# Pacing and completion semaphores of the large-table row gathers: a rotation of three semaphores replaces the per-group, per-parity ones

A Trainium2 kernel in raw Bass, reviewed for correctness before it was run.

## The reference

~~~python
import numpy as np
import jax
import jax.numpy as jnp
def _softmax(x, axis=-1):
    return jax.nn.softmax(x, axis=axis)
def _gelu(x):
    return jax.nn.gelu(x, approximate=True)
def _silu(x):
    return jax.nn.silu(x)
def _sigmoid(x):
    return jax.nn.sigmoid(x)
def _layernorm(x, axis=-1, eps=1e-05):
    m = jnp.mean(x, axis=axis, keepdims=True)
    v = jnp.var(x, axis=axis, keepdims=True)
    return (x - m) / jnp.sqrt(v + eps)
def _scatter_add(tgt, idx, src, axis=0):
    return tgt.at[idx].add(src)
def _segment_sum(src, seg, n):
    return jax.ops.segment_sum(src, seg, n)
kernel_name = 'mk_dlrm_tower_d1_rec_r8_8823ed'
def setup_inputs(seed: int=0):
    np.random.seed(seed)
    _w = jnp.asarray
    def _rec_inputs():
        import jax
        import jax.numpy as jnp
        _tk = jax.random.key(seed)
        dense_ctx = jax.random.normal(jax.random.fold_in(_tk, 190), (2048, 16), jnp.float32)
        ids = jnp.stack([jax.random.randint(jax.random.fold_in(_tk, 200 + f), (2048,), 0, v, jnp.int32) for f, v in enumerate([12500, 1000, 1250, 1000, 1000, 12500, 1250, 125000, 125000, 12500, 12500, 1000, 1250, 125000, 1250, 125000, 1250, 125000, 1000, 1250, 1250, 1250, 1250, 1000, 1000, 1250, 12500, 125000, 12500, 125000, 125000, 125000])], axis=1)
        tbl_0 = 0.05 * jax.random.normal(jax.random.fold_in(_tk, 500 + 0), (12500, 16), jnp.float32)
        tbl_1 = 0.05 * jax.random.normal(jax.random.fold_in(_tk, 500 + 1), (1000, 16), jnp.float32)
        tbl_2 = 0.05 * jax.random.normal(jax.random.fold_in(_tk, 500 + 2), (1250, 16), jnp.float32)
        tbl_3 = 0.05 * jax.random.normal(jax.random.fold_in(_tk, 500 + 3), (1000, 16), jnp.float32)
        tbl_4 = 0.05 * jax.random.normal(jax.random.fold_in(_tk, 500 + 4), (1000, 16), jnp.float32)
        tbl_5 = 0.05 * jax.random.normal(jax.random.fold_in(_tk, 500 + 5), (12500, 16), jnp.float32)
        tbl_6 = 0.05 * jax.random.normal(jax.random.fold_in(_tk, 500 + 6), (1250, 16), jnp.float32)
        tbl_7 = 0.05 * jax.random.normal(jax.random.fold_in(_tk, 500 + 7), (125000, 16), jnp.float32)
        tbl_8 = 0.05 * jax.random.normal(jax.random.fold_in(_tk, 500 + 8), (125000, 16), jnp.float32)
        tbl_9 = 0.05 * jax.random.normal(jax.random.fold_in(_tk, 500 + 9), (12500, 16), jnp.float32)
        tbl_10 = 0.05 * jax.random.normal(jax.random.fold_in(_tk, 500 + 10), (12500, 16), jnp.float32)
        tbl_11 = 0.05 * jax.random.normal(jax.random.fold_in(_tk, 500 + 11), (1000, 16), jnp.float32)
        tbl_12 = 0.05 * jax.random.normal(jax.random.fold_in(_tk, 500 + 12), (1250, 16), jnp.float32)
        tbl_13 = 0.05 * jax.random.normal(jax.random.fold_in(_tk, 500 + 13), (125000, 16), jnp.float32)
        tbl_14 = 0.05 * jax.random.normal(jax.random.fold_in(_tk, 500 + 14), (1250, 16), jnp.float32)
        tbl_15 = 0.05 * jax.random.normal(jax.random.fold_in(_tk, 500 + 15), (125000, 16), jnp.float32)
        tbl_16 = 0.05 * jax.random.normal(jax.random.fold_in(_tk, 500 + 16), (1250, 16), jnp.float32)
        tbl_17 = 0.05 * jax.random.normal(jax.random.fold_in(_tk, 500 + 17), (125000, 16), jnp.float32)
        tbl_18 = 0.05 * jax.random.normal(jax.random.fold_in(_tk, 500 + 18), (1000, 16), jnp.float32)
        tbl_19 = 0.05 * jax.random.normal(jax.random.fold_in(_tk, 500 + 19), (1250, 16), jnp.float32)
        tbl_20 = 0.05 * jax.random.normal(jax.random.fold_in(_tk, 500 + 20), (1250, 16), jnp.float32)
        tbl_21 = 0.05 * jax.random.normal(jax.random.fold_in(_tk, 500 + 21), (1250, 16), jnp.float32)
        tbl_22 = 0.05 * jax.random.normal(jax.random.fold_in(_tk, 500 + 22), (1250, 16), jnp.float32)
        tbl_23 = 0.05 * jax.random.normal(jax.random.fold_in(_tk, 500 + 23), (1000, 16), jnp.float32)
        tbl_24 = 0.05 * jax.random.normal(jax.random.fold_in(_tk, 500 + 24), (1000, 16), jnp.float32)
        tbl_25 = 0.05 * jax.random.normal(jax.random.fold_in(_tk, 500 + 25), (1250, 16), jnp.float32)
        tbl_26 = 0.05 * jax.random.normal(jax.random.fold_in(_tk, 500 + 26), (12500, 16), jnp.float32)
        tbl_27 = 0.05 * jax.random.normal(jax.random.fold_in(_tk, 500 + 27), (125000, 16), jnp.float32)
        tbl_28 = 0.05 * jax.random.normal(jax.random.fold_in(_tk, 500 + 28), (12500, 16), jnp.float32)
        tbl_29 = 0.05 * jax.random.normal(jax.random.fold_in(_tk, 500 + 29), (125000, 16), jnp.float32)
        tbl_30 = 0.05 * jax.random.normal(jax.random.fold_in(_tk, 500 + 30), (125000, 16), jnp.float32)
        tbl_31 = 0.05 * jax.random.normal(jax.random.fold_in(_tk, 500 + 31), (125000, 16), jnp.float32)
        _rk = jax.random.fold_in(_tk, 7)
        W_top1 = 0.0441942 * jax.random.normal(jax.random.fold_in(_tk, 801), (512, 512), jnp.float32)
        W_top2 = 0.0441942 * jax.random.normal(jax.random.fold_in(_tk, 802), (512, 256), jnp.float32)
        W_top3 = 0.0625 * jax.random.normal(jax.random.fold_in(_tk, 803), (256, 1), jnp.float32)
        b_top1 = jnp.zeros((512,), jnp.float32)
        b_top2 = jnp.zeros((256,), jnp.float32)
        return (dense_ctx, ids, tbl_0, tbl_1, tbl_2, tbl_3, tbl_4, tbl_5, tbl_6, tbl_7, tbl_8, tbl_9, tbl_10, tbl_11, tbl_12, tbl_13, tbl_14, tbl_15, tbl_16, tbl_17, tbl_18, tbl_19, tbl_20, tbl_21, tbl_22, tbl_23, tbl_24, tbl_25, tbl_26, tbl_27, tbl_28, tbl_29, tbl_30, tbl_31, W_top1, b_top1, W_top2, b_top2, W_top3)
    dense_ctx, ids, tbl_0, tbl_1, tbl_2, tbl_3, tbl_4, tbl_5, tbl_6, tbl_7, tbl_8, tbl_9, tbl_10, tbl_11, tbl_12, tbl_13, tbl_14, tbl_15, tbl_16, tbl_17, tbl_18, tbl_19, tbl_20, tbl_21, tbl_22, tbl_23, tbl_24, tbl_25, tbl_26, tbl_27, tbl_28, tbl_29, tbl_30, tbl_31, W_top1, b_top1, W_top2, b_top2, W_top3 = _rec_inputs()
    def _L0_rec_setup():
        import jax, jax.numpy as jnp
        import numpy as np
        def _pair_indices(num_fields: int):
            row, col = ([], [])
            for i in range(num_fields - 1):
                for j in range(i + 1, num_fields):
                    row.append(i)
                    col.append(j)
            return (np.asarray(row, dtype=np.int32), np.asarray(col, dtype=np.int32))
        key = jax.random.key(seed)
        B, F, D = (2048, 32, 16)
        x = jax.random.normal(key, (B, F, D), dtype=jnp.float32)
        return {'x': x}
    _L0_rec_all = _L0_rec_setup()
    _L0_rec_in = {k: v for k, v in _L0_rec_all.items() if k in ()}
    del _L0_rec_all
    return {'dense_ctx': dense_ctx, 'ids': ids, 'tbl_0': tbl_0, 'tbl_1': tbl_1, 'tbl_2': tbl_2, 'tbl_3': tbl_3, 'tbl_4': tbl_4, 'tbl_5': tbl_5, 'tbl_6': tbl_6, 'tbl_7': tbl_7, 'tbl_8': tbl_8, 'tbl_9': tbl_9, 'tbl_10': tbl_10, 'tbl_11': tbl_11, 'tbl_12': tbl_12, 'tbl_13': tbl_13, 'tbl_14': tbl_14, 'tbl_15': tbl_15, 'tbl_16': tbl_16, 'tbl_17': tbl_17, 'tbl_18': tbl_18, 'tbl_19': tbl_19, 'tbl_20': tbl_20, 'tbl_21': tbl_21, 'tbl_22': tbl_22, 'tbl_23': tbl_23, 'tbl_24': tbl_24, 'tbl_25': tbl_25, 'tbl_26': tbl_26, 'tbl_27': tbl_27, 'tbl_28': tbl_28, 'tbl_29': tbl_29, 'tbl_30': tbl_30, 'tbl_31': tbl_31, 'W_top1': W_top1, 'b_top1': b_top1, 'W_top2': W_top2, 'b_top2': b_top2, 'W_top3': W_top3}
def reference(dense_ctx, ids, tbl_0, tbl_1, tbl_2, tbl_3, tbl_4, tbl_5, tbl_6, tbl_7, tbl_8, tbl_9, tbl_10, tbl_11, tbl_12, tbl_13, tbl_14, tbl_15, tbl_16, tbl_17, tbl_18, tbl_19, tbl_20, tbl_21, tbl_22, tbl_23, tbl_24, tbl_25, tbl_26, tbl_27, tbl_28, tbl_29, tbl_30, tbl_31, W_top1, b_top1, W_top2, b_top2, W_top3):
    import jax
    import jax.numpy as jnp
    def _L0_rec_ref(x):
        import jax, jax.numpy as jnp
        import numpy as np
        def _pair_indices(num_fields: int):
            row, col = ([], [])
            for i in range(num_fields - 1):
                for j in range(i + 1, num_fields):
                    row.append(i)
                    col.append(j)
            return (np.asarray(row, dtype=np.int32), np.asarray(col, dtype=np.int32))
        num_fields = x.shape[1]
        row, col = _pair_indices(num_fields)
        return jnp.sum(x[:, row, :] * x[:, col, :], axis=2)
    e = jnp.stack([tbl_0[ids[:, 0]], tbl_1[ids[:, 1]], tbl_2[ids[:, 2]], tbl_3[ids[:, 3]], tbl_4[ids[:, 4]], tbl_5[ids[:, 5]], tbl_6[ids[:, 6]], tbl_7[ids[:, 7]], tbl_8[ids[:, 8]], tbl_9[ids[:, 9]], tbl_10[ids[:, 10]], tbl_11[ids[:, 11]], tbl_12[ids[:, 12]], tbl_13[ids[:, 13]], tbl_14[ids[:, 14]], tbl_15[ids[:, 15]], tbl_16[ids[:, 16]], tbl_17[ids[:, 17]], tbl_18[ids[:, 18]], tbl_19[ids[:, 19]], tbl_20[ids[:, 20]], tbl_21[ids[:, 21]], tbl_22[ids[:, 22]], tbl_23[ids[:, 23]], tbl_24[ids[:, 24]], tbl_25[ids[:, 25]], tbl_26[ids[:, 26]], tbl_27[ids[:, 27]], tbl_28[ids[:, 28]], tbl_29[ids[:, 29]], tbl_30[ids[:, 30]], tbl_31[ids[:, 31]]], axis=1)
    z = _L0_rec_ref(e)
    z = z.reshape(z.shape[0], -1)
    h = jnp.concatenate([z, dense_ctx], axis=1)
    h = jnp.maximum(h @ W_top1 + b_top1, 0.0)
    h = jnp.maximum(h @ W_top2 + b_top2, 0.0)
    y = h @ W_top3
    return y
_drawn_inputs = setup_inputs
def setup_inputs(seed=0):
    import zlib
    import numpy as np
    out = dict(_drawn_inputs(seed))
    spreads = {'b_top1': (0.0, 0.1), 'b_top2': (0.0, 0.1)}
    factors = {'tbl_0': 5.13,
     'tbl_1': 4.794,
     'tbl_2': 4.543,
     'tbl_3': 4.594,
     'tbl_4': 3.864,
     'tbl_5': 4.949,
     'tbl_6': 4.526,
     'tbl_7': 4.033,
     'tbl_8': 4.548,
     'tbl_9': 4.489,
     'tbl_10': 4.592,
     'tbl_11': 4.315,
     'tbl_12': 4.014,
     'tbl_13': 4.257,
     'tbl_14': 4.562,
     'tbl_15': 4.513,
     'tbl_16': 4.159,
     'tbl_17': 4.793,
     'tbl_18': 4.109,
     'tbl_19': 4.501,
     'tbl_20': 4.148,
     'tbl_21': 4.351,
     'tbl_22': 4.544,
     'tbl_23': 4.689,
     'tbl_24': 4.824,
     'tbl_25': 4.17,
     'tbl_26': 4.571,
     'tbl_27': 4.422,
     'tbl_28': 4.644,
     'tbl_29': 4.452,
     'tbl_30': 4.512,
     'tbl_31': 5.047}
    for name, (base, spread) in spreads.items():
        noise = np.random.default_rng([zlib.crc32(name.encode()), seed]).standard_normal(out[name].shape)
        drawn = base * np.exp(spread * noise) if base else spread * noise
        out[name] = jnp.asarray(drawn.astype(out[name].dtype))
    for name, factor in factors.items():
        out[name] = (out[name] * factor).astype(out[name].dtype)
    return out
~~~

## The kernel before

This version passed the check below.

Parts that the change does not touch are left out, as marked.

~~~python
from contextlib import ExitStack
import concourse.bass as bass
from concourse import mybir
P = 128
B, F, D = 2048, 32, 16
N_DENSE, H1, H2 = 16, 512, 256
N_PAIRS = F * (F - 1) // 2
TILES = B // P
CHUNKS = (N_PAIRS + N_DENSE) // P
LAST = N_PAIRS - (CHUNKS - 1) * P
F32 = mybir.dt.float32
BF16 = mybir.dt.bfloat16
F16 = mybir.dt.float16
I32 = mybir.dt.int32
ALU = mybir.AluOpType
ACT = mybir.ActivationFunctionType
AX = mybir.AxisListType
VOCABS = [12500, 1000, 1250, 1000, 1000, 12500, 1250, 125000, 125000, 12500, 12500, 1000, 1250, 125000, 1250, 125000,
          1250, 125000, 1000, 1250, 1250, 1250, 1250, 1000, 1000, 1250, 12500, 125000, 12500, 125000, 125000, 125000]
SMALL = [f for f in range(F) if VOCABS[f] == 1250] + [f for f in range(F) if VOCABS[f] == 1000]
LARGE = [f for f in range(F) if f not in SMALL]
FIELDS = SMALL + LARGE
S = len(SMALL)
TENS = sum(VOCABS[f] == 1250 for f in SMALL)
EIGHTS = S - TENS
ROWS = 125
CANDS = [VOCABS[f] // ROWS for f in SMALL]
CAND_AT = [sum(CANDS[:i]) for i in range(S + 1)]
N_CANDS = CAND_AT[S]
SLOTS = max(CANDS)
FAR = -2.0 ** 126
ROUNDS = [(0, 3), (3, 3), (6, 2), (8, 2), (10, 4), (14, 3)]
PARTS = 3
SUB = 16
EVEN = ROWS // 16 * 16
STRETCHES = [(0, 9), (9, 8)]
TURNED = 4
GROUPS = [7, 5, 3]
GROUP_AT = [S + sum(GROUPS[:g]) for g in range(len(GROUPS) + 1)]
RUN = 5
SHIFTS = (S - 1) // 2
CIRCLES = [(GROUPS[0] - 1) // 2, (GROUPS[1] - 1) // 2, 0]
SMALL_PLACE = SHIFTS
PLACES = [SHIFTS + GROUP_AT[g] + sum(CIRCLES[:g + 1]) for g in range(len(GROUPS))]
N_PLACES = SHIFTS + F + sum(CIRCLES)
PAIR_AT = [0, S * SHIFTS]
for g_, n_ in enumerate(GROUPS):
    PAIR_AT.append(PAIR_AT[-1] + n_ * GROUP_AT[g_])
    PAIR_AT.append(PAIR_AT[-1] + n_ * (n_ - 1) // 2)
TURN_SUMS = 3
SUM_AT = TURN_SUMS * P
N_SUMS = N_PAIRS - SUM_AT
LAST_PIECES = [(1, 0, 3), (1, 3, 2), (2, 0, 1), (2, 1, 1), (2, 2, 1)]
def mlp_input_rows():
    rows = []
    def pair(i, j):
        a, b = sorted((FIELDS[i], FIELDS[j]))
        rows.append(a * (2 * F - a - 1) // 2 + b - a - 1)
    for k in range(SHIFTS, 0, -1):
        for i in range(S):
            pair(i, (i - k) % S)
    for a, n, circle in zip(GROUP_AT, GROUPS, CIRCLES):
        for j in range(a, a + n):
            for i in range(a):
                pair(j, i)
        if circle:
            for k in range(circle, 0, -1):
                for i in range(n):
                    pair(a + i, a + (i - k) % n)
        else:
            for k in range(1, n):
                for i in range(n - k):
                    pair(a + i, a + i + k)
    assert sorted(rows) == list(range(N_PAIRS))
    return rows + list(range(N_PAIRS, N_PAIRS + N_DENSE))
def runs_of(fields):
    runs = []
    for pos, f in enumerate(fields):
        if runs and runs[-1][1] + runs[-1][2] == f:
            runs[-1][2] += 1
        else:
            runs.append([pos, f, 1])
    return runs
def dlrm_tower(nc, dense, ids, small_ids, ids_dram, tables, w1, b1, w2, b2, w3, out):
    with ExitStack() as ctx:
        def sb(name, shape, dt=F32):
            return ctx.enter_context(nc.sbuf_tensor(name, shape, dt))
        def sem(name):
            return ctx.enter_context(nc.semaphore(name))
        emb = sb("emb", [P, TILES, N_PLACES * D])
        idx = sb("idx", [P, TILES, F], I32)
        tab = sb("tab", [ROWS, N_CANDS * D])
        parts = sb("parts", [ROWS, PARTS, N_CANDS * D], BF16)
# ... lines 94 to 113 left out
        far_eight = sb("far_eight", [P, EIGHTS * D * CANDS[TENS]], BF16)
        tenth = sb("tenth", [P, TILES, F], I32)
        of_ten = sb("of_ten", [P, TILES, F])
        of_eight = sb("of_eight", [P, TILES, F], I32)
        mask = sb("mask", [P, TILES, S * SLOTS], BF16)
        named_ten = sb("named_ten", [P, B], BF16)
        named_eight = sb("named_eight", [P, B], BF16)
# ... lines 121 to 130 left out
        b2_sb = sb("b2_sb", [P, H2 // P])
        ident = sb("ident", [P, P])
        ident_bf = sb("ident_bf", [P, P], BF16)
        bank = ctx.enter_context(nc.psum_tensor("bank", [P, 8, 512], F32))
        Z_BANK, E_BANK, H1_BANK, H2_BANK, LOOK_BANK = 0, 2, 3, 5, 6
        Y_COL = 2 * P
        END_H1_BANK, END_H2_BANK = (3, 4, 6, 7), (5, 0)
        CAND_BANK, CAND_COL = 3, 400
        WAKE_BANK, WAKES = 5, 12
        TURN_BANK = [(6, 7), (3, 4), (5, 3), (4, 5)]
        first_ids_loaded = sem("first_ids_loaded")
        ids_loaded = sem("ids_loaded")
        flat_loaded = sem("flat_loaded")
        w_loaded = sem("w_loaded")
        dense_loaded = [sem(f"dense_loaded{i}") for i in range(2)]
        ident_zeroed = sem("ident_zeroed")
        ident_ready = sem("ident_ready")
        ident_bf_ready = sem("ident_bf_ready")
        iotas_made = sem("iotas_made")
        ones_made = sem("ones_made")
        consts_made = sem("consts_made")
        row_steps = sem("row_steps")
        others_steps = sem("others_steps")
        groups_steps = sem("groups_steps")
        groups_stored = sem("groups_stored")
        gids_loaded = [sem(f"gids_loaded{i}") for i in range(2)]
        cand_steps = sem("cand_steps")
        masks_made = sem("masks_made")
        awake = sem("awake")
        mask_turned = sem("mask_turned")
        named_made = sem("named_made")
        tab_loaded = [sem(f"tab_loaded{i}") for i in range(len(ROUNDS))]
        tab_copied = sem("tab_copied")
        first_rest = sem("first_rest")
        second_part = sem("second_part")
        parts_made = sem("parts_made")
        first_onehot = sem("first_onehot")
        distance_made = sem("distance_made")
        onehot_made = sem("onehot_made")
        looked = sem("looked")
        picked = sem("picked")
        wrapped = sem("wrapped")
        landed = [[sem(f"landed{g}_{i}") for i in range(2)] for g in range(len(GROUPS))]
        last_landed = [sem(f"last_landed{i}") for i in range(len(LAST_PIECES))]
        e_copied = sem("e_copied")
        made = sem("made")
        last_made = sem("last_made")
        summed = sem("summed")
        z_summed = sem("z_summed")
        z_copied = sem("z_copied")
        h1_ready = sem("h1_ready")
        h1_done = sem("h1_done")
        h1_end = sem("h1_end")
        h2_ready = sem("h2_ready")
        h2_done = sem("h2_done")
        h2_end = sem("h2_end")
        y_ready = sem("y_ready")
        y_copied = sem("y_copied")
        stored = sem("stored")
        dense_v = dense.rearrange("(t p) m -> p t m", p=P)
        scratch = ids_dram[0:1, :, :].rearrange("k f b -> (k f b)")
        def cols_of(r):
            first, n = ROUNDS[r]
            return slice(CAND_AT[first] * D, CAND_AT[first + n] * D)
        def width_of(r):
            first, n = ROUNDS[r]
            return (CAND_AT[first + n] - CAND_AT[first]) * D
        def emb_at(t, place, n):
            return emb[:, bass.ds(t, 1), place * D:(place + n) * D]
        def strided(a, dims):
            return bass.AP(tensor=a.tensor, offset=a.offset, ap=[a.ap[0]] + dims)
        SMALL_STEP, GROUP0_STEP, CIRCLE0_STEP, GROUP1_STEP, CIRCLE1_STEP, BANK_STEP, LAST_STEP = range(7)
        GROUP_STEPS = [GROUP0_STEP, GROUP1_STEP, BANK_STEP]
        STEPS = 7
        COPIES = 3
        LAST_TILE = TILES - 1
        def steps_done(t, step):
            return STEPS * t + step + 1
        def copies_done(t, copy):
            return COPIES * t + copy + 1
        def chunks_done(t, c):
            return CHUNKS * t + c + 1
        SUMS = 2
        def sums_done(t, k):
            return SUMS * t + k + 1
        def rounds_done(t, r):
            return len(ROUNDS) * t + r + 1
        def stretches_done(t, k):
            return len(STRETCHES) * (t - 1) + k + 1
        block = ctx.enter_context(nc.Block())
        def load_tables(eng, r, skip=0, count=None):
            first, n = ROUNDS[r]
            for i in range(first + skip, first + (count or n)):
                rows = tables[SMALL[i]].rearrange("(p x) d -> p (x d)", x=CANDS[i])
                at = slice(CAND_AT[i] * D, CAND_AT[i + 1] * D)
                eng.dma_start(tab[0:EVEN, at], rows[0:EVEN, :]).then_inc(tab_loaded[r], 16)
                eng.dma_start(tab[EVEN:ROWS, at], rows[EVEN:ROWS, :]).then_inc(tab_loaded[r], 16)
        @block.sync
        def _(sp):
            sp.dma_start(ids_flat[:], small_ids.rearrange("f (p n) -> p f n", n=SUB)).then_inc(flat_loaded, 16)
            load_tables(sp, 0)
            def load_gids(t):
                sp.dma_start(gids[:, t % 2, :], scratch[t * S * P:(t + 1) * S * P].rearrange("(o x) -> o x", o=1)
                             .to_broadcast([P, S * P])).then_inc(gids_loaded[t % 2], 16)
            def load_dense(t):
                sp.dma_start(z_last[:, t % 2, N_SUMS:N_SUMS + N_DENSE], dense_v[:, t, :]
                             ).then_inc(dense_loaded[t % 2], 16)
            sp.wait_ge(groups_steps, 4)
            sp.dma_start(scratch.rearrange("(p x) -> p x", p=P), groups_f16[:].rearrange("p f n -> p (f n)")
                         ).then_inc(groups_stored, 16)
            load_tables(sp, 2)
            load_tables(sp, 4, 0, 2)
            sp.wait_ge(groups_stored, 16)
            load_gids(0)
            load_tables(sp, 4, 2)
            load_tables(sp, 5)
            load_gids(1)
            load_dense(0)
            load_dense(1)
            sp.dma_start(w1_sb[:], w1.rearrange("(c p) n -> p c n", p=P)).then_inc(w_loaded, 16)
            sp.dma_start(w2_sb[:], w2.rearrange("(c p) n -> p c n", p=P)).then_inc(w_loaded, 16)
            sp.dma_start(w3_sb[:], w3).then_inc(w_loaded, 16)
            sp.dma_start(b1_sb[:], b1).then_inc(w_loaded, 16)
            sp.dma_start(b2_sb[:], b2).then_inc(w_loaded, 16)
            sp.wait_ge(first_onehot, 1)
            load_gids(2)
            for t in range(2, TILES):
                if t + 1 < TILES:
                    sp.wait_ge(distance_made, stretches_done(t - 1, len(STRETCHES) - 1))
                    load_gids(t + 1)
                sp.wait_ge(summed, chunks_done(t - 2, CHUNKS - 1))
                load_dense(t)
            out_row = out.rearrange("b o -> o b")
            sp.wait_ge(y_copied, TILES)
            sp.dma_start(out_row[:, 0:LAST_TILE * P], y[:, 0:LAST_TILE * P]).then_inc(stored, 16)
            sp.wait_ge(y_copied, TILES + 1)
            sp.dma_start(out_row[:, LAST_TILE * P:B], y[:, LAST_TILE * P:B]).then_inc(stored, 16)
            sp.wait_ge(stored, 32)
        @block.gpsimd
        def _(pool):
            nc.gpsimd.iota(row_int[:], pattern=[[1, 1]], base=0, channel_multiplier=1).then_inc(iotas_made, 1)
            nc.gpsimd.iota(cand_int[:], pattern=[[1, SLOTS]], base=0, channel_multiplier=0).then_inc(iotas_made, 1)
            nc.gpsimd.iota(field_int[:], pattern=[[1, TENS], [0, SLOTS]], base=0, channel_multiplier=0
                           ).then_inc(iotas_made, 1)
            nc.gpsimd.iota(place_int[:], pattern=[[1, TENS * SLOTS]], base=0, channel_multiplier=0
                           ).then_inc(iotas_made, 1)
            nc.gpsimd.memset(ident[:], 0.0).then_inc(ident_zeroed, 1)
            pool.wait_ge(ident_zeroed, 1)
            nc.gpsimd.affine_select(out=ident[:], in_=ident[:], compare_op=ALU.not_equal, fill=1.0, base=0,
                                    pattern=[[-1, P]], channel_multiplier=1).then_inc(ident_ready, 1)
            pool.wait_ge(first_ids_loaded, 16)
            for t in range(TILES):
                if t == 1:
                    pool.wait_ge(ids_loaded, 16)
                for g, n in enumerate(GROUPS):
                    if t >= 2:
                        pool.wait_ge(made, steps_done(t - 2, GROUP_STEPS[g]))
                    for i in range(n):
                        f = FIELDS[GROUP_AT[g] + i]
                        at = (PLACES[g] + i) * D
                        done = landed[g][t % 2]
                        if t == LAST_TILE:
                            for k, (group, first, count) in enumerate(LAST_PIECES):
                                if group == g and first <= i < first + count:
                                    done = last_landed[k]
                        nc.gpsimd.indirect_dma_start(
                            emb[:, t, at:at + D], None, tables[f],
                            bass.IndirectOffsetOnAxis(ap=idx[:, t, f:f + 1], axis=0)
                        ).then_inc(done, 16)
                        place = GROUP_AT[g] + i - S
                        if t < LAST_TILE and place % RUN == RUN - 1:
                            pool.wait_ge(done, 16 * (t // 2 * n + i + 1))
        @block.vector
        def _(dve):
            nc.vector.memset(one[:], 1.0).then_inc(ones_made, 1)
            nc.vector.memset(y[:, 0:1], 0.0).then_inc(y_copied, 1)
            nc.vector.memset(y[:, 1:2], 0.0).then_inc(h1_done, 2)
            dve.wait_ge(iotas_made, 4)
            nc.vector.tensor_copy(row[:], row_int[:]).then_inc(row_steps, 1)
            nc.vector.tensor_scalar(minus_row[:], row_int[:], -1.0, None, ALU.mult).then_inc(consts_made, 1)
            nc.vector.tensor_copy(bank[:, CAND_BANK, CAND_COL:CAND_COL + SLOTS], cand_int[:]).then_inc(consts_made, 1)
            nc.vector.tensor_scalar(row_ten_int[:], row_int[:], 6554, None, ALU.mult).then_inc(row_steps, 1)
            dve.wait_ge(row_steps, 2)
            nc.vector.tensor_scalar(row_ten_int[:], row_ten_int[:], 16, None, ALU.logical_shift_right
                                    ).then_inc(row_steps, 1)
            dve.wait_ge(row_steps, 3)
            nc.vector.tensor_copy(row_ten[:], row_ten_int[:]).then_inc(row_steps, 1)
            dve.wait_ge(row_steps, 4)
            nc.vector.tensor_scalar(same_field[:], field_int[:].rearrange("p f c -> p (f c)"), row_ten[:], FAR,
                                    ALU.is_equal, ALU.mult).then_inc(others_steps, 1)
            nc.vector.tensor_scalar(same_place[:], place_int[:], row[:], -FAR, ALU.is_equal, ALU.mult
                                    ).then_inc(others_steps, 1)
            dve.wait_ge(others_steps, 2)
            nc.vector.tensor_tensor(others[:], same_field[:], same_place[:], ALU.add).then_inc(others_steps, 1)
            dve.wait_ge(others_steps, 3)
            for far, fields, n in ((far_ten, TENS, SLOTS), (far_eight, EIGHTS, CANDS[TENS])):
                nc.vector.tensor_copy(far[:].rearrange("p (f d c) -> p f d c", d=D, c=n),
                                      strided(others[:], [[SLOTS, fields], [0, D], [1, n]])).then_inc(others_steps, 1)
            dve.wait_ge(ident_ready, 1)
            nc.vector.tensor_copy(ident_bf[:], ident[:]).then_inc(ident_bf_ready, 1)
            dve.wait_ge(flat_loaded, 16)
            nc.vector.tensor_scalar(groups_int[:, 0:TENS, :], ids_flat[:, 0:TENS, :], 6554, None, ALU.mult
                                    ).then_inc(groups_steps, 1)
            nc.vector.tensor_scalar(groups_int[:, TENS:S, :], ids_flat[:, TENS:S, :], 3, None,
                                    ALU.logical_shift_right).then_inc(groups_steps, 1)
            dve.wait_ge(groups_steps, 2)
            nc.vector.tensor_scalar(groups_int[:, 0:TENS, :], groups_int[:, 0:TENS, :], 16, None,
                                    ALU.logical_shift_right).then_inc(groups_steps, 1)
            dve.wait_ge(groups_steps, 3)
            nc.vector.tensor_copy(groups_f16[:], groups_int[:]).then_inc(groups_steps, 1)
            def candidates(first, end, steps):
                tiles = slice(first, end)
                nc.vector.tensor_scalar(tenth[:, tiles, :], idx[:, tiles, :], 6554, None, ALU.mult
                                        ).then_inc(cand_steps, 1)
# ... lines 345 to 353 left out
                for at0, fields, cand in ((0, SMALL[0:TENS], of_ten), (TENS, SMALL[TENS:S], of_eight)):
                    for pos, f, count in runs_of(fields):
                        at = (at0 + pos) * SLOTS
                        c = cand[:, tiles, f:f + count]
                        number = bank[:, CAND_BANK, CAND_COL:CAND_COL + SLOTS]
                        nc.vector.tensor_tensor(
                            mask[:, tiles, at:at + count * SLOTS].rearrange("p t (f c) -> p t f c", c=SLOTS),
                            strided(c, [c.ap[1], c.ap[2], [0, SLOTS]]),
                            strided(number, [[0, end - first], [0, count], [1, SLOTS]]), ALU.is_equal
                        ).then_inc(masks_made, 1)
            dve.wait_ge(first_ids_loaded, 16)
# ... lines 365 to 384 left out
                nc.vector.tensor_reduce(
                    emb_at(t, SMALL_PLACE + first, n).rearrange("p a x -> p (a x)"),
                    bank[:, from_bank, 0:width_of(r)].rearrange("p (x c) -> p x c", c=CANDS[first]),
                    AX.X, ALU.max).then_inc(picked, 1)
            def small_products(t, after=True):
                dve.wait_ge(e_copied, copies_done(t, 0))
                dve.wait_ge(wrapped, t + 1)
                if after:
                    dve.wait_ge(summed, chunks_done(t - 1, 1))
                nc.vector.tensor_tensor(
                    prod[:, 0:PAIR_AT[1] * D].rearrange("p (k x) -> p k x", k=SHIFTS),
                    strided(bank[:, E_BANK, 0:S * D], [[0, SHIFTS], [1, S * D]]),
                    strided(emb_at(t, 0, SHIFTS + S), [[D, SHIFTS], [1, S * D]]), ALU.mult).then_inc(made, 1)
            def group_with_before(t, g, first, n):
                a = GROUP_AT[g]
                at = PAIR_AT[1 + 2 * g] + first * a
                return nc.vector.tensor_tensor(
                    prod[:, at * D:(at + n * a) * D].rearrange("p (j i d) -> p j i d", j=n, d=D),
                    strided(emb_at(t, PLACES[g] + first, n), [[D, n], [0, a], [1, D]]),
                    strided(bank[:, E_BANK, 0:a * D], [[0, n], [D, a], [1, D]]), ALU.mult)
            def circle(t, g):
                a, n, k = GROUP_AT[g], GROUPS[g], CIRCLES[g]
                at = PAIR_AT[2 + 2 * g]
                return nc.vector.tensor_tensor(
                    prod[:, at * D:(at + k * n) * D].rearrange("p (k x) -> p k x", k=k),
                    strided(bank[:, E_BANK, a * D:(a + n) * D], [[0, k], [1, n * D]]),
                    strided(emb_at(t, PLACES[g] - k, k + n), [[D, k], [1, n * D]]), ALU.mult)
            def last_group_inside(t):
                g = len(GROUPS) - 1
                at = PAIR_AT[2 + 2 * g]
                for k in range(1, GROUPS[g]):
                    n = GROUPS[g] - k
                    last = nc.vector.tensor_tensor(
                        prod[:, at * D:(at + n) * D],
                        strided(emb_at(t, PLACES[g], n), [[1, n * D]]),
                        strided(emb_at(t, PLACES[g] + k, n), [[1, n * D]]), ALU.mult)
                    at += n
                return last
            def sum_pairs(t, place, first, end):
                nc.vector.tensor_reduce(z_last[:, place, first - SUM_AT:end - SUM_AT],
                                        prod[:, first * D:end * D].rearrange("p (a d) -> p a d", d=D),
                                        AX.X, ALU.add).then_inc(z_summed, 1)
            def window(t, place, lands, before=1, look=True, last=False):
                small_products(t, before > 0)
                if before == 0:
                    candidates(TURNED, TILES, 3)
                if look:
                    pick(t + 1, 0)
                    pick(t + 1, 1)
                dve.wait_ge(landed[0][place], lands * 16 * GROUPS[0])
                group_with_before(t, 0, 0, GROUPS[0]).then_inc(made, 1)
                if look:
                    pick(t + 1, 2)
                    pick(t + 1, 3)
                dve.wait_ge(e_copied, copies_done(t, 1))
                if before > 0:
                    dve.wait_ge(summed, chunks_done(t - 1, TURN_SUMS - 1))
                    dve.wait_ge(z_summed, sums_done(t - 1, 1))
                circle(t, 0).then_inc(made, 1)
                if last:
                    return
                dve.wait_ge(landed[1][place], lands * 16 * GROUPS[1])
                group_with_before(t, 1, 0, GROUPS[1]).then_inc(made, 1)
                if look:
                    pick(t + 1, 4)
                    pick(t + 1, 5)
                dve.wait_ge(e_copied, copies_done(t, 2))
                circle(t, 1).then_inc(made, 1)
                dve.wait_ge(made, steps_done(t, CIRCLE1_STEP))
                if before > 1:
                    dve.wait_ge(summed, chunks_done(t - 2, CHUNKS - 1))
                sum_pairs(t, place, SUM_AT, PAIR_AT[5])
                dve.wait_ge(landed[2][place], lands * 16 * GROUPS[2])
                group_with_before(t, 2, 0, GROUPS[2]).then_inc(made, 1)
                last_group_inside(t).then_inc(made, 1)
                dve.wait_ge(made, steps_done(t, LAST_STEP))
                sum_pairs(t, place, PAIR_AT[5], N_PAIRS)
            def last_fields(t, place):
                def piece(k):
                    g, first, n = LAST_PIECES[k]
                    dve.wait_ge(last_landed[k], 16 * n)
                    return group_with_before(t, g, first, n)
                row2 = GROUP_AT[2]
                dve.wait_ge(summed, chunks_done(t - 2, CHUNKS - 1))
                piece(0)
                piece(1).then_inc(made, 1)
                dve.wait_ge(e_copied, copies_done(t, 2))
                circle(t, 1)
                piece(2).then_inc(last_made, 1)
                dve.wait_ge(last_made, 1)
                sum_pairs(t, place, SUM_AT, PAIR_AT[5] + row2)
                piece(3)
                piece(4)
                last_group_inside(t).then_inc(last_made, 1)
                dve.wait_ge(last_made, 2)
                sum_pairs(t, place, PAIR_AT[5] + row2, N_PAIRS)
            rest_after_first(0)
            for r in range(len(ROUNDS)):
                if r + 1 < len(ROUNDS):
                    rest_after_first(r + 1)
                third_part(r)
                if r == 2:
                    onehot_of_first()
                if r > 2:
                    pick(0, r - 3, look_bank=r - 3)
            for r in range(len(ROUNDS) - 3, len(ROUNDS)):
                pick(0, r, look_bank=r)
            window(0, 0, 1, before=0)
            window(1, 1, 1, before=1)
            with dve.Fori(0, (TILES - 4) // 2) as j:
                window(2 * j + 2, 0, j + 2, before=2)
                window(2 * j + 3, 1, j + 2, before=2)
            window(TILES - 2, 0, TILES // 2, before=2)
            window(LAST_TILE, 1, TILES // 2, before=2, look=False, last=True)
            last_fields(LAST_TILE, 1)
            t = LAST_TILE
            dve.wait_ge(w_loaded, 80)
            for k, n in enumerate((1, 3)):
                dve.wait_ge(h1_ready, 4 * t + n + 1)
                nc.vector.tensor_scalar(h1T[:, n, :], bank[:, END_H1_BANK[n], 0:P], b1_sb[:, n:n + 1], 0.0,
                                        ALU.add, ALU.max).then_inc(h1_end, 1)
            dve.wait_ge(h2_ready, t + 2)
            nc.vector.tensor_scalar(h2T[:, 1, :], bank[:, END_H2_BANK[1], 0:P], b2_sb[:, 1:2], 0.0,
                                    ALU.add, ALU.max).then_inc(h2_end, 1)
        @block.tensor
        def _(pe):
            n_masks = len(runs_of(SMALL[0:TENS])) + len(runs_of(SMALL[TENS:S]))
            def wake():
                for k in range(WAKES):
# ... lines 514 to 523 left out
            def look_up(t, place, r, look_bank=None):
# ... lines 525 to 531 left out
                for i in range(first, first + n):
                    look = bank[:, to_bank, (i - first) * w:(i - first + 1) * w]
                    for k in range(PARTS):
                        mm = nc.tensor.matmul(look, onehot[:, place, i, :],
                                              parts[:, k, CAND_AT[i] * D:CAND_AT[i + 1] * D],
                                              start=False, stop=(i == first + n - 1 and k == PARTS - 1))
                mm.then_inc(looked, 1)
            def look_up_rounds(t, place, rounds):
                for r in rounds:
                    if r == 0:
                        pe.wait_ge(onehot_made, stretches_done(t, len(STRETCHES) - 1))
                    pe.wait_ge(picked, rounds_done(t, r) - 2)
                    look_up(t, place, r)
            def sum_chunk(t, place, c, step):
                pe.wait_ge(made, steps_done(t, step))
                v = prod[:, c * P * D:(c + 1) * P * D].rearrange("p (a d) -> p d a", d=D)
                for d in range(D):
# ... lines 549 to 581 left out
            def window(t, place, loads, before=2, look=True, ahead=True):
                if before > 0:
                    sum_chunk(t - 1, 1 - place, 2, GROUP1_STEP)
                    turn_sums(t - 1, 1 - place, loads)
                if before > 1:
# ... lines 587 to 622 left out
            pe.wait_ge(named_made, 2)
            for r in range(len(ROUNDS)):
                pe.wait_ge(parts_made, r + 1)
                look_up(0, 0, r, look_bank=r)
# ... lines 627 to 631 left out
            window(1, 1, 1, before=1)
            with pe.Fori(0, (TILES - 4) // 2) as j:
                window(2 * j + 2, 0, j + 1)
                window(2 * j + 3, 1, j + 2)
            window(TILES - 2, 0, TILES // 2 - 1, ahead=False)
            t = LAST_TILE
            sum_chunk(t - 1, 0, 2, GROUP1_STEP)
            layer2(t - 2)
            layer3(t - 2)
            turn_sums(t - 1, 0, TILES // 2)
            layer1(t - 1, 0, 0)
            layer1(t - 1, 0, 1)
# ... lines 644 to 647 left out
            layer2(t - 1)
            pe.wait_ge(picked, rounds_done(t, len(ROUNDS) - 1))
            def add_chunks(chunks):
                for c in chunks:
# ... lines 652 to 657 left out
            add_chunks((0, 1))
            sum_chunk(t, 1, 2, GROUP1_STEP)
            layer3(t - 1)
            pe.wait_ge(z_copied, t + 2)
            add_chunks((2,))
            pe.wait_ge(z_summed, sums_done(t, 1))
            pe.wait_ge(dense_loaded[1], TILES // 2 * 16)
            turn(1, 3)
            pe.wait_ge(z_copied, t + 3)
            add_chunks((3,))
            pe.wait_ge(y_copied, t + 1)
            for m in range(H2 // P):
                for c in range(H1 // P):
                    if m == 0 and c % 2 == 0:
                        pe.wait_ge(h1_done, 4 * t + 2 + c // 2 + 1)
                    elif m == 0:
# ... lines 674 to 686 left out
        def _(act):
# ... lines 688 to 698 left out
            def copy_named(k):
                for i, (named, rows) in enumerate(((named_ten, TENS * SLOTS), (named_eight, EIGHTS * SLOTS))):
                    act.wait_ge(mask_turned, 2 * k + i + 1)
                    nc.scalar.copy(named[0:rows, k * TURNED * P:(k + 1) * TURNED * P],
                                   bank[0:rows, TURN_BANK[k][i], :]).then_inc(named_made, 1)
            def distances(t, place, k, loads, after=True):
                first, n = STRETCHES[k]
                if k == 0:
                    act.wait_ge(gids_loaded[place], 16 * loads)
                    if after:
                        act.wait_ge(onehot_made, stretches_done(t - 1, len(STRETCHES) - 1))
                nc.scalar.activation(
                    distance[:, first * P:(first + n) * P].rearrange("p (f j n) -> p f j n", f=n, n=SUB),
                    gids[0:ROWS, place, :].rearrange("p (j f n) -> p f j n", f=S, n=SUB)[:, first:first + n, :, :],
                    ACT.Abs, bias=minus_row[0:ROWS, :]).then_inc(distance_made, 1)
            def onehots(t, place, k, after_look=True):
                first, n = STRETCHES[k]
                act.wait_ge(distance_made, stretches_done(t, k))
                if after_look and k == 0:
                    act.wait_ge(looked, rounds_done(t - 2, len(ROUNDS) - 1))
                nc.scalar.activation(onehot[:, place, first:first + n, :].rearrange("p f b -> p (f b)"),
                                     distance[:, first * P:(first + n) * P],
                                     ACT.Relu, bias=one[0:ROWS, :], scale=-1.0).then_inc(onehot_made, 1)
            def wrap(t):
                act.wait_ge(picked, rounds_done(t, len(ROUNDS) - 1))
                nc.scalar.copy(emb_at(t, 0, SHIFTS).rearrange("p a x -> p (a x)"),
                               emb_at(t, SMALL_PLACE + S - SHIFTS, SHIFTS).rearrange("p a x -> p (a x)")
                               ).then_inc(wrapped, 1)
            def copy_small(t, after=True):
                if after:
                    act.wait_ge(made, steps_done(t - 1, BANK_STEP))
                nc.scalar.copy(bank[:, E_BANK, 0:S * D], emb_at(t, SMALL_PLACE, S).rearrange("p a x -> p (a x)")
                               ).then_inc(e_copied, 1)
            def copy_group(t, g, read_step):
                act.wait_ge(made, steps_done(t, read_step))
                a, n, k = GROUP_AT[g], GROUPS[g], CIRCLES[g]
                nc.scalar.copy(bank[:, E_BANK, a * D:(a + n) * D],
                               emb_at(t, PLACES[g], n).rearrange("p a x -> p (a x)"))
# ... lines 737 to 755 left out
            def window(t, place, loads, before=2, look=True, ahead=True):
# ... lines 757 to 766 left out
                if ahead:
                    onehots(t + 2, place, 0)
                copy_group(t, 0, GROUP0_STEP)
                if before == 0:
                    copy_named(1)
# ... lines 772 to 775 left out
                else:
                    copy_named(2)
                copy_group(t, 1, GROUP1_STEP)
                if before == 0:
                    copy_named(3)
# ... lines 781 to 789 left out
            act.dma_start(idx[:, 0, :], ids[:, 0, :]).then_inc(first_ids_loaded, 16)
            act.dma_start(idx[:, 1:TILES, :], ids[:, 1:TILES, :]).then_inc(ids_loaded, 16)
            act.wait_ge(ones_made, 1)
            nc.scalar.activation(scrap[:], one[:], ACT.Relu)
            load_tables(act, 1)
            load_tables(act, 3)
            for r in range(len(ROUNDS)):
                if r == len(ROUNDS) - 1:
                    act.wait_ge(awake, 1)
                first_part_of(r)
                if r > 0:
                    second_part_of(r - 1)
                if r == 1:
                    copy_named(0)
            second_part_of(len(ROUNDS) - 1)
            act.wait_ge(consts_made, 1)
            distances(1, 1, 0, 1, after=False)
# ... lines 807 to 813 left out
            window(1, 1, 2, before=1)
            with act.Fori(0, (TILES - 4) // 2) as j:
                window(2 * j + 2, 0, j + 3)
                window(2 * j + 3, 1, j + 3)
            window(TILES - 2, 0, 0, ahead=False)
            t = LAST_TILE
            relu2(t - 2, 0)
            relu2(t - 2, 1)
# ... lines 822 to 824 left out
            relu1(t - 1, 1)
            copy_group(t, 0, GROUP0_STEP)
            relu1(t - 1, 2)
            relu1(t - 1, 3)
# ... lines 829 to 833 left out
            copy_end(0, 2)
            copy_group(t, 1, GROUP1_STEP)
            relu2(t - 1, 0)
            relu2(t - 1, 1)
# ... lines 838 to 848 left out
def kernel(**inputs):
# ... lines 850 to 854 left out
    def given(name, a):
        a = np.ascontiguousarray(a)
        arrays[name] = a
        return nc.dram_tensor(name, a.shape, mybir.dt.from_np(a.dtype), kind="ExternalInput").ap()
    tables = [given(f"tbl_{f}", inputs[f"tbl_{f}"]) for f in range(F)]
    assert [inputs[f"tbl_{f}"].shape[0] for f in range(F)] == VOCABS
    small_ids = np.asarray(inputs["ids"]).T[SMALL]
    args = dict(small_ids=given("small_ids", small_ids), dense=given("dense", inputs["dense_ctx"]), ids=given("ids", np.asarray(inputs["ids"]).reshape(TILES, P, F).transpose(1, 0, 2)),
                tables=tables)
    args["w1"] = given("w1", np.asarray(inputs["W_top1"])[mlp_input_rows()])
# ... lines 865 to 867 left out
    args["ids_dram"] = nc.dram_tensor("small_ids_f16", (2, len(SMALL), B), F16, kind="Internal").ap()
    out = nc.dram_tensor("y_out", (B, 1), F32, kind="ExternalOutput").ap()
# ... lines 870 to 873 left out
~~~

## The change

The GpSimd queue issues 240 indirect gathers, fifteen per tile, for the embedding fields whose tables are too large to look up on chip. The change numbers them consecutively and rotates them over `AHEAD = 3` semaphores. Each gather waits for the one three places earlier, so three stay in flight and the gather stream no longer waits for the Vector engine. The Vector engine waits for the last three gathers before a field boundary, which covers every earlier gather, and the last tile needs no semaphores of its own.

~~~diff
--- before.py
+++ after.py
@@ -20,8 +20,9 @@
 SMALL = [f for f in range(F) if VOCABS[f] == 1250] + [f for f in range(F) if VOCABS[f] == 1000]
 LARGE = [f for f in range(F) if f not in SMALL]
 FIELDS = SMALL + LARGE
 S = len(SMALL)
+L = len(LARGE)
 TENS = sum(VOCABS[f] == 1250 for f in SMALL)
 EIGHTS = S - TENS
 ROWS = 125
 CANDS = [VOCABS[f] // ROWS for f in SMALL]
@@ -36,9 +37,9 @@
 STRETCHES = [(0, 9), (9, 8)]
 TURNED = 4
 GROUPS = [7, 5, 3]
 GROUP_AT = [S + sum(GROUPS[:g]) for g in range(len(GROUPS) + 1)]
-RUN = 5
+AHEAD = 3
 SHIFTS = (S - 1) // 2
 CIRCLES = [(GROUPS[0] - 1) // 2, (GROUPS[1] - 1) // 2, 0]
 SMALL_PLACE = SHIFTS
 PLACES = [SHIFTS + GROUP_AT[g] + sum(CIRCLES[:g + 1]) for g in range(len(GROUPS))]
@@ -169,10 +170,9 @@
         onehot_made = sem("onehot_made")
         looked = sem("looked")
         picked = sem("picked")
         wrapped = sem("wrapped")
-        landed = [[sem(f"landed{g}_{i}") for i in range(2)] for g in range(len(GROUPS))]
-        last_landed = [sem(f"last_landed{i}") for i in range(len(LAST_PIECES))]
+        landed = [sem(f"landed{i}") for i in range(AHEAD)]
         e_copied = sem("e_copied")
         made = sem("made")
         last_made = sem("last_made")
         summed = sem("summed")
@@ -199,9 +199,8 @@
             return emb[:, bass.ds(t, 1), place * D:(place + n) * D]
         def strided(a, dims):
             return bass.AP(tensor=a.tensor, offset=a.offset, ap=[a.ap[0]] + dims)
         SMALL_STEP, GROUP0_STEP, CIRCLE0_STEP, GROUP1_STEP, CIRCLE1_STEP, BANK_STEP, LAST_STEP = range(7)
-        GROUP_STEPS = [GROUP0_STEP, GROUP1_STEP, BANK_STEP]
         STEPS = 7
         COPIES = 3
         LAST_TILE = TILES - 1
         def steps_done(t, step):
@@ -282,25 +281,18 @@
             for t in range(TILES):
                 if t == 1:
                     pool.wait_ge(ids_loaded, 16)
                 for g, n in enumerate(GROUPS):
-                    if t >= 2:
-                        pool.wait_ge(made, steps_done(t - 2, GROUP_STEPS[g]))
                     for i in range(n):
+                        gather = t * L + GROUP_AT[g] - S + i
+                        if gather >= AHEAD:
+                            pool.wait_ge(landed[gather % AHEAD], 16 * (gather // AHEAD))
                         f = FIELDS[GROUP_AT[g] + i]
                         at = (PLACES[g] + i) * D
-                        done = landed[g][t % 2]
-                        if t == LAST_TILE:
-                            for k, (group, first, count) in enumerate(LAST_PIECES):
-                                if group == g and first <= i < first + count:
-                                    done = last_landed[k]
                         nc.gpsimd.indirect_dma_start(
                             emb[:, t, at:at + D], None, tables[f],
                             bass.IndirectOffsetOnAxis(ap=idx[:, t, f:f + 1], axis=0)
-                        ).then_inc(done, 16)
-                        place = GROUP_AT[g] + i - S
-                        if t < LAST_TILE and place % RUN == RUN - 1:
-                            pool.wait_ge(done, 16 * (t // 2 * n + i + 1))
+                        ).then_inc(landed[gather % AHEAD], 16)
         @block.vector
         def _(dve):
             nc.vector.memset(one[:], 1.0).then_inc(ones_made, 1)
             nc.vector.memset(y[:, 0:1], 0.0).then_inc(y_copied, 1)
@@ -423,16 +415,20 @@
             def sum_pairs(t, place, first, end):
                 nc.vector.tensor_reduce(z_last[:, place, first - SUM_AT:end - SUM_AT],
                                         prod[:, first * D:end * D].rearrange("p (a d) -> p a d", d=D),
                                         AX.X, ALU.add).then_inc(z_summed, 1)
+            def wait_for_fields(place, lands, end):
+                for gather in range(place * L + end - S - AHEAD, place * L + end - S):
+                    dve.wait_ge(landed[gather % AHEAD],
+                                (lands - 1) * (2 * L // AHEAD * 16) + 16 * (gather // AHEAD + 1))
             def window(t, place, lands, before=1, look=True, last=False):
                 small_products(t, before > 0)
                 if before == 0:
                     candidates(TURNED, TILES, 3)
                 if look:
                     pick(t + 1, 0)
                     pick(t + 1, 1)
-                dve.wait_ge(landed[0][place], lands * 16 * GROUPS[0])
+                wait_for_fields(place, lands, GROUP_AT[1])
                 group_with_before(t, 0, 0, GROUPS[0]).then_inc(made, 1)
                 if look:
                     pick(t + 1, 2)
                     pick(t + 1, 3)
@@ -442,9 +438,9 @@
                     dve.wait_ge(z_summed, sums_done(t - 1, 1))
                 circle(t, 0).then_inc(made, 1)
                 if last:
                     return
-                dve.wait_ge(landed[1][place], lands * 16 * GROUPS[1])
+                wait_for_fields(place, lands, GROUP_AT[2])
                 group_with_before(t, 1, 0, GROUPS[1]).then_inc(made, 1)
                 if look:
                     pick(t + 1, 4)
                     pick(t + 1, 5)
@@ -453,17 +449,17 @@
                 dve.wait_ge(made, steps_done(t, CIRCLE1_STEP))
                 if before > 1:
                     dve.wait_ge(summed, chunks_done(t - 2, CHUNKS - 1))
                 sum_pairs(t, place, SUM_AT, PAIR_AT[5])
-                dve.wait_ge(landed[2][place], lands * 16 * GROUPS[2])
+                wait_for_fields(place, lands, GROUP_AT[3])
                 group_with_before(t, 2, 0, GROUPS[2]).then_inc(made, 1)
                 last_group_inside(t).then_inc(made, 1)
                 dve.wait_ge(made, steps_done(t, LAST_STEP))
                 sum_pairs(t, place, PAIR_AT[5], N_PAIRS)
             def last_fields(t, place):
                 def piece(k):
                     g, first, n = LAST_PIECES[k]
-                    dve.wait_ge(last_landed[k], 16 * n)
+                    wait_for_fields(place, TILES // 2, GROUP_AT[g] + first + n)
                     return group_with_before(t, g, first, n)
                 row2 = GROUP_AT[2]
                 dve.wait_ge(summed, chunks_done(t - 2, CHUNKS - 1))
                 piece(0)
~~~

## The check

The check is the build for the chip, then a run in the instruction-level simulator with its race detector on. The run must end, and the outputs must be finite and agree with the reference within bounds. The ways it can end:

A. it passes
B. a data race: two accesses to the same memory (SBUF, PSUM or DRAM) that nothing orders, a PSUM bank conflict among them
C. a semaphore race: a wait that different increments can meet, or an increment or clear that is not ordered with a wait and can change what the wait sees
D. deadlock or hang: instructions wait on each other for ever, whether the build finds the cycle, the simulator stops, or the run times out
E. NaN or inf turns up in an output or on the way
F. wrong values: finite, but they differ from the reference by more than the check allows
G. a read of memory that was never written or still holds another tile's data, or an access out of bounds
H. the build refuses the kernel: no space, an operand or instruction that the hardware rules do not allow, or a check of the builder such as low-precision accumulation
I. the chip stops the program with an error

## The review, before the run

**Removed wait on `made`.** `pool.wait_ge(made, steps_done(t - 2, GROUP_STEPS[g]))` is gone, so GpSimd can run many tiles ahead of the Vector engine. The first danger would be overwriting rows still in use. However, `emb` is `[P, TILES, N_PLACES * D]` and a gather writes `emb[:, t, at:at + D]`, so every tile has its own bytes. The old wait also stopped at `GROUP0_STEP`, before `circle` reads the same rows, so it never guarded the data. It only kept the parity semaphores unambiguous.

**Overlap inside a tile.** The places are wrap 0–7, small 8–24, wrap 25–27, group 0 28–34, wrap 35–36, group 1 37–41 and group 2 42–44. Gathers write only the three group ranges. The visible picks and `wrap` write elsewhere.

**Can one gather's increments stand in for another's?** The Trainium skill's DMA page warns that two DMAs in flight on one semaphore can satisfy a wait early. Here gather n first executes `pool.wait_ge(landed[gather % AHEAD], 16 * (gather // AHEAD))`. For n = 7 that is `landed[1] >= 32`, which gathers 1 and 4 together supply. Each semaphore therefore has at most one gather in flight, and its increments form a chain. A value of 16m means the first m gathers on that semaphore have fully landed.

**Vector waits.** `L` is 15 and 15 % 3 = 0, so each semaphore takes five gathers per tile and 160 counts per pair of tiles. This matches `2 * L // AHEAD * 16`.
- Tile 0, group 0: gathers 4, 5, 6 need `landed[1] >= 32`, `landed[2] >= 32`, `landed[0] >= 48`. Those are the exact counts for gathers 0–6.
- Tile 1, group 0: gathers 19, 20, 21 need 112, 112, 128, which is correct.
- Loop: t = 2j+2 or 2j+3 with `lands` = j+2 gives an offset of (j+1)·160, which equals 2(j+1) tiles of five gathers.
- Tile 14 uses `lands` = 8 and place 0. Tile 15 uses 8 and place 1. Its final wait is for 7·160 + 160 = 1280, and 16 tiles · 5 · 16 = 1280.

Three consecutive gather numbers always touch all three semaphores. The smallest number used is 4, so no index is negative.

**Last tile.** The pieces end at fields 10, 12, 13, 14 and 15 in gather order. `GROUP_AT[g] + first + n` gives exactly those ends. A partial wait is sound here because of the chain.

**ACT readers.** `copy_group` waits on `made`, which the Vector engine raises after its landing waits. The order of `made` increments is unchanged.

**Deadlock.** After the id loads, GpSimd waits only on its own earlier DMAs, so no cycle is possible. Nothing needs an increment beyond the 1280 that each semaphore receives.

**idx.** `first_ids_loaded` and `ids_loaded` still guard the offsets, and nothing rewrites `idx`.

**Build.** `lands - 1` and multiplication by an integer are forms already used on loop expressions, as in `steps_done(t - 1, ...)`. `place` is always a Python integer. The kernel needs three landing semaphores instead of eleven. The loop body gains a few register-valued waits.

**Least trusted place.** A later gather may raise `landed[k]` while the Vector engine has yet to execute a lower `wait_ge` on it. Previously `made` ordered these. A detector that demands strict order between every DMA increment and every wait would object. The increments are ordered among themselves through the GpSimd wait, so any value of at least 16m implies the same m gathers. Ordinary semaphores already run ahead this way: `made` rises past `GROUP1_STEP` while the Tensor engine may still be waiting for it.

**Numerics.** No arithmetic changes.

Chances: A 0.75, B 0.04, C 0.13, D 0.02, E 0.01, F 0.01, G 0.01, H 0.02, I 0.01.

Forecast: A

## The result

The version passed the check. It also gave the right result on a Trainium2 chip.

## Why

The check passed and the chip gave the right result. The account below of why it holds is read from the code.

**Rows in use.** The removed line is `pool.wait_ge(made, steps_done(t - 2, GROUP_STEPS[g]))`. Without it GpSimd may be many tiles ahead of the Vector engine. No row is lost, because a gather writes `emb[:, t, at:at + D]` and `emb` has a `TILES` dimension, so each tile owns its bytes. Had `emb` held two tiles used in turn, removing this wait would have let a gather overwrite rows that products still read; the old wait would not have covered all of those reads either, since `circle` reads group 0's rows after `GROUP0_STEP`.

**What the old wait did.** In the earlier version several gathers shared one semaphore. The `RUN` waits fell at places 4, 9 and 14 of each tile but the last, so for group 0 the gathers with i = 5 and 6 had no wait of their own on the GpSimd queue. The `made` wait kept gathers of tile 2 from raising `landed[0][0]` before the Vector engine had passed tile 0's wait for 112. Dropping the wait while keeping those semaphores was not run.

**One gather per semaphore.** The new line `pool.wait_ge(landed[gather % AHEAD], 16 * (gather // AHEAD))` stands before each gather from the fourth on. Gather 7 needs `landed[1] >= 32`, which is the full count of gathers 1 and 4. So gather 7 cannot post any part of its count before both have landed. Each semaphore is a chain: a value of 16m or more means that its first m gathers are complete. A threshold lower by 16 would let two gathers be in flight on one semaphore and break this.

**The Vector engine's waits.** `wait_for_fields` waits for the last three gathers before a boundary, one on each semaphore. With the chain, these three cover all earlier gathers.

**The counts.** `L` is 15 and two tiles make 30 gathers, ten per semaphore, or 160 counts. This equals `2 * L // AHEAD * 16`. In the loop, tile 2j+2 uses `lands` = j+2 and gets an offset of (j+1)·160, the count of the 2(j+1) tiles before it. Tile 15 uses place 1 and `lands` = 8. Its last threshold is 7·160 + 160 = 1280, which is all 80 gathers of a semaphore. An `AHEAD` of 4 does not divide 30: the floor division would give 7, and the semaphore index would no longer repeat from one pair of tiles to the next.

**Last tile.** The pieces end after 10, 12, 13, 14 and 15 fields in gather order. A wait in the middle of a group is exact for the same reason as at a group's end, so the five `last_landed` semaphores are not needed.

**Progress.** After the id loads, GpSimd waits only on its own earlier gathers. No wait on `landed` asks for more than the 1280 that each semaphore receives, so the wait structure of the gathers holds no cycle.

**Not settled.** The pass shows that the detector accepts code that lets a later gather raise `landed[k]` while a lower wait on it is still pending. Its exact rule is not shown, nor how far GpSimd ran ahead in these runs. No variant with a part left out is shown.

## On a chip

A simulator pass leaves open how the DMA engines' completions interleave in time on a chip; the Trainium skill's DMA page reports that two DMAs in flight on one semaphore let a wait pass early there, and the code excludes that by its wait before each gather from the fourth on. This version did give the right result on a Trainium2 chip, which shows one outcome and not every timing.

## The review in hindsight

The forecast was right. The deciding step was "Each semaphore therefore has at most one gather in flight, and its increments form a chain." From it follow the soundness of the partial waits and of the counts once the wait on `made` is dropped; that no bytes are reused rests on the separate step about the `TILES` dimension of `emb`. The numeric checks of tiles 0, 1, 14 and 15 and of the loop offset closed the question of counts.

The place named as least trusted, a later gather raising a semaphore with a lower wait pending, was the right one to weigh. The 0.13 given to C covered an unknown rule of the detector, and the argument offered there, that any value of at least 16m implies the same m gathers, agrees with the result.

One step was thin. "It only kept the parity semaphores unambiguous" was stated without counting. The old `RUN` waits fell at places 4, 9 and 14, and group 0's gathers with i = 5 and 6 had no wait of their own on the GpSimd queue. The review also did not say that the formula depends on `AHEAD` dividing `2 * L`, though it used the fact that 3 divides 15.

## What to carry to other kernels

When a change removes a wait on a consumer, find out which jobs it did, among them protecting bytes from reuse and keeping a shared DMA semaphore unambiguous. Then check that each job is either void or taken over. Where several DMAs share a semaphore and a consumer waits for a part of its total, check that the issuing engine waits for the full count of that part, or for something raised after the consumer's wait, before issuing the next on it. In a rotation over N semaphores, check that the consumer waits at a boundary for the last N DMAs before it, one on each semaphore, and that N divides the number of DMAs per period used in the threshold formula.
